# A change to a kernel

A Trainium2 kernel in Tile for eight cores. Each change is traced through the code before it is run; then its result is given, and at the end why.

## The inputs

From the reference program:

~~~python
kernel_name = 'mk_adaln_d1_jaxref_r4_b2df3d'
~~~

The reference program's inputs, by name, type and shape, before any split over the cores:

~~~text
L0_attn_x: bfloat16 [2, 2048, 256]
L0_attn_Wq: bfloat16 [256, 256]
L0_attn_bq: bfloat16 [256]
L0_attn_Aq: bfloat16 [8, 256]
L0_attn_Bq: bfloat16 [256, 8]
L0_attn_Wk: bfloat16 [256, 256]
L0_attn_bk: bfloat16 [256]
L0_attn_Ak: bfloat16 [8, 256]
L0_attn_Bk: bfloat16 [256, 8]
L0_attn_Wv: bfloat16 [256, 256]
L0_attn_bv: bfloat16 [256]
L0_attn_Av: bfloat16 [8, 256]
L0_attn_Bv: bfloat16 [256, 8]
L0_attn_Wo: bfloat16 [256, 256]
L0_attn_bo: bfloat16 [256]
L0_attn_Ao: bfloat16 [8, 256]
L0_attn_Bo: bfloat16 [256, 8]
L0_ffn_gate_w: bfloat16 [8, 256]
L0_ffn_shared_gate: bfloat16 [512, 256]
L0_ffn_shared_up: bfloat16 [512, 256]
L0_ffn_shared_down: bfloat16 [256, 512]
L0_ffn_r_gate: bfloat16 [8, 512, 256]
L0_ffn_r_up: bfloat16 [8, 512, 256]
L0_ffn_r_down: bfloat16 [8, 256, 512]
L0_c: bfloat16 [2, 256]
L0_wmod: bfloat16 [256, 1536]
~~~

## The kernel

This version passes the check below.

~~~python
import numpy as np
import concourse.bass as bass
import concourse.tile as tile
from concourse import mybir
dt = mybir.dt
AF = mybir.ActivationFunctionType
OP = mybir.AluOpType
F32, F16, BF, I32 = dt.float32, dt.float16, dt.bfloat16, dt.int32
KAPPA = 3.6
EPS = 1e-5
SQRT_MAGIC = 532487669.0
NQ = 128
FLOOR = 768
NBS = (3, 2)
def input_shard_spec():
    return {"L0_attn_x": ("core_a", None, None), "L0_c": ("core_a", None)}
def _constants():
    c = np.zeros((128, 4 * 128 + 2), np.float32)
    c[:, 0:128] = np.eye(128)
    for r in range(4):
        a = 32 * r
        c[a : a + 16, 128 + a + 16] = 1.0
        c[a : a + 16, 256 + a : 256 + a + 16] = KAPPA * KAPPA
        c[a + 16, 384 + a : 384 + a + 32] = 1.0
        c[a + 16, 512] = 1.0
        c[a + 16, 513] = -1.0
    return c.astype(mybir.dt.np(BF))
def kernel(tc: tile.TileContext, ins: dict, outs: list) -> None:
    nc = tc.nc
    P = "L0_attn_"
    x_d = ins[P + "x"]
    out_d = outs[0]
    PS = bass.MemoryType.PSUM
    ET = mybir.EngineType
    with (
        nc.allow_low_precision(reason="16-bit operands of matmuls"),
        tc.manual_schedule(),
        tc.tile_pool(name="sb", bufs=1) as sb,
        tc.tile_pool(name="pp", bufs=5) as pp,
        tc.tile_pool(name="psS", bufs=1, space=PS) as psS,
        tc.tile_pool(name="psA", bufs=1, space=PS) as psA,
        tc.tile_pool(name="psM", bufs=2, space=PS) as psM,
    ):
        wk_cm = tc.tile_pool(name="wk", bufs=2)
        wk = wk_cm.__enter__()
        pro_cm = tc.tile_pool(name="pro", bufs=1)
        pro = pro_cm.__enter__()
        cols = [0]
        cost = [0.0]
        def mm(o, lhsT, rhs, **kw):
            n = 1
            for d in rhs.shape[1:]:
                n *= d
            cols[0] += n
            cost[0] += max(67.0, n / 2.4)
            nc.tensor.matmul(o, lhsT, rhs, skip_group_check=True, **kw)
        heat = sb.tile([128, 512], BF, name="heat")
        nc.vector.memset(heat[:], 0.0)
        def warm(n):
            if n > 0:
                t = psM.tile([128, 512], F32, name="warm", tag="m")
                for _ in range(n):
                    mm(t[:], heat[:, 0:128], heat[:], start=True, stop=True)
        pid = nc.sync.partition_id()
        X = [pro.tile([128, 4, 256], BF, name=f"X{j}") for j in range(4)]
        WT = {n: pro.tile([128, 2, 256], BF, name="WT" + n) for n in "kqv"}
        Wo = pro.tile([128, 2, 256], BF, name="Wo")
        pair_of = {"k": ("kq", 0), "q": ("kq", 1), "v": ("vo", 0), "o": ("vo", 1)}
        A2, B2 = {}, {}
        for p2 in ("kq", "vo"):
            A2[p2] = pro.tile([64, 256], BF, name="A2" + p2)
            B2[p2] = pro.tile([128, 2, 2, 32], BF, name="B2" + p2)
            nc.vector.memset(B2[p2][:], 0.0)
        def load_x(j):
            src = x_d[0, bass.ds(((pid + j) % 4) * 512, 512), :]
            nc.sync.dma_start(X[j][:], src.rearrange("(t p) d -> p t d", p=128))
        def load_a(eng, n):
            p2, i = pair_of[n]
            eng.dma_start(A2[p2][32 * i : 32 * i + 8, :], ins[P + "A" + n][:, :])
        def load_b(eng, n):
            p2, i = pair_of[n]
            eng.dma_start(B2[p2][:, :, i, 0:8], ins[P + "B" + n][:, :].rearrange("(t p) c -> p t c", p=128))
        wmod = pro.tile([128, 2, 1536], BF, name="wmod")
        wm_src = ins["L0_wmod"][:, :].rearrange("(t p) c -> p t c", p=128)
        rows = {}
        for n in ("bq", "bv"):
            rows[n] = pro.tile([1, 16, 32], BF, name="row" + n)
            nc.vector.memset(rows[n][:], 0.0)
        def load_row(n):
            nc.gpsimd.dma_start(rows[n][:, :, 0:16], ins[P + n][:].rearrange("(o h d) -> o h d", o=1, d=16))
        tab = sb.tile([128, 514], BF, name="tab")
        nc.gpsimd.dma_start(tab[:], nc.inline_tensor(_constants(), name="cst_tab")[:])
        idb, s1, kmask = tab[:, 0:128], tab[:, 128:256], tab[:, 256:384]
        cc_ = pro.tile([128, 2], BF, name="cc_")
        nc.scalar.dma_start(cc_[:], ins["L0_c"][0, :].rearrange("(t p) -> p t", p=128))
        load_x(0)
        load_b(nc.scalar, "k")
        load_b(nc.scalar, "q")
        nc.scalar.preload_act_table_set("exp_and_others")
        nc.gpsimd.dma_start(wmod[:, :, 0:512], wm_src[:, :, 0:512])
        nc.sync.dma_start_transpose(WT["k"][:], ins[P + "Wk"][:, :])
        nc.sync.dma_start_transpose(WT["q"][:], ins[P + "Wq"][:, :])
        load_a(nc.gpsimd, "k")
        load_a(nc.gpsimd, "q")
        load_row("bq")
        load_b(nc.gpsimd, "v")
        load_b(nc.gpsimd, "o")
        load_a(nc.gpsimd, "v")
        load_a(nc.gpsimd, "o")
        nc.sync.dma_start_transpose(WT["v"][:], ins[P + "Wv"][:, :])
        load_x(1)
        load_x(2)
        load_x(3)
        nc.sync.dma_start(wmod[:, :, 512:1536], wm_src[:, :, 512:1536])
        nc.sync.dma_start(Wo[:], ins[P + "Wo"][:, :].rearrange("(t p) c -> p t c", p=128))
        bq_row = rows["bq"][:].rearrange("o h d -> o (h d)")
        bv_row = rows["bv"][:].rearrange("o h d -> o (h d)")
        bo_bc = pro.tile([128, 256], BF, name="bo_bc")
        gwn = pro.tile([8, 256], BF, name="gwn")
        def load_rest():
            load_row("bv")
            nc.gpsimd.dma_start(bo_bc[:], ins[P + "bo"][:].partition_broadcast(128))
            nc.gpsimd.dma_start(gwn[:], ins["L0_ffn_gate_w"][:, :])
        wgT = sb.tile([128, 2, 4608], BF, name="wgT")
        wuT = sb.tile([128, 2, 4608], BF, name="wuT")
        wdT = sb.tile([128, 4, 2304], BF, name="wdT")
        for dst, rn, sn in ((wgT, "r_gate", "shared_gate"), (wuT, "r_up", "shared_up")):
            nc.sync.dma_start_transpose(dst[:, :, 4096:4608], ins["L0_ffn_" + sn][:, :])
            nc.sync.dma_start_transpose(dst[:, :, 0:4096], ins["L0_ffn_" + rn][:, :, :].rearrange("e f h -> (e f) h"))
        nc.sync.dma_start_transpose(wdT[:, :, 2048:2304], ins["L0_ffn_shared_down"][:, :])
        nc.sync.dma_start_transpose(wdT[:, :, 0:2048], ins["L0_ffn_r_down"][:, :, :].rearrange("e h f -> (e h) f"))
        wkT = pro.tile([128, 2, 16, 32], F16, name="wkT")
        wqT = pro.tile([128, 2, 16, 32], F16, name="wqT")
        wks = pro.tile([128, 2, 16, 32], F16, name="wks", tag="wks")
        for t in (wkT, wqT, wks):
            nc.vector.memset(t[:], 0.0)
        ones = sb.tile([128, 128], BF, name="ones")
        nc.vector.memset(ones[:], 1.0)
        V = [sb.tile([128, 4, 302], BF, name=f"V{j}") for j in range(4)]
        def vh(j):
            return V[j][:, :, 0:288].rearrange("p t (h d) -> p t h d", d=18)
        def v_pad(j, eng):
            eng.memset(vh(j)[:, :, :, 16:18], 1.0)
            eng.memset(V[j][:, :, 288:302], 0.0)
        mhalf = sb.tile([128, 4], F32, name="mhalf")
        nc.gpsimd.memset(mhalf[:], -0.5)
        id16 = sb.tile([128, 128], F16, name="id16")
        nc.vector.tensor_copy(id16[:], idb)
        sgn = sb.tile([128, 2], F32, name="sgn")
        nc.vector.tensor_copy(sgn[:], tab[:, 512:514])
        kone, qneg = sgn[:, 0:1], sgn[:, 1:2]
        selF = sb.tile([128, 128], F32, name="selF")
        th = pro.tile([128, 2], F32, name="th")
        sc2 = pro.tile([128, 2], F16, name="sc2")
        sa = sb.tile([128, 2], F32, name="sa")
        ca1 = sb.tile([128, 2], F32, name="ca1")
        ca2 = sb.tile([128, 2], F32, name="ca2")
        def mod_cols(mp, ms):
            for k, m in enumerate(ms):
                for h in range(2):
                    for t in range(2):
                        nc.tensor.matmul(
                            mp[:, 2 * k + h : 2 * k + h + 1],
                            wmod[:, t, 256 * m + 128 * h : 256 * m + 128 * h + 128],
                            sc2[:, t : t + 1],
                            start=(t == 0),
                            stop=(t == 1),
                            skip_group_check=True,
                        )
        bt = {p2: pro.tile([64, 256], BF, name="bt" + p2) for p2 in ("kq", "vo")}
        def lora_bt(p2, bp):
            for t in range(2):
                mm(bp[:, 128 * t : 128 * t + 128], B2[p2][:, t].rearrange("p n r -> p (n r)"), idb, start=True, stop=True)
            nc.vector.tensor_copy(bt[p2][:], bp)
        def lora(n, o, a_t=None):
            p2, i = pair_of[n]
            rows_ = slice(32 * i, 32 * i + 8)
            for cc in range(2):
                mm(o[:, cc, :], A2[p2][rows_, 128 * cc : 128 * cc + 128], bt[p2][rows_, :], start=True, stop=True, tile_position=(32 * i, 0))
        def w_out(dst, n, o):
            nc.vector.scalar_tensor_tensor(out=dst, in0=o, scalar=2.0, in1=WT[n][:].rearrange("p c (h d) -> p c h d", d=16), op0=OP.mult, op1=OP.add)
        gm = pro.tile([128, 4, 128], F16, name="gm")
        st = pro.tile([128, 16, 6], F32, name="st")
        mv = pro.tile([128, 16, 2], F32, name="mv")
        rs = pro.tile([128, 16], F32, name="rs")
        nm = pro.tile([128, 16], F32, name="nm")
        zt = {}
        def zb(t):
            if t // 4 not in zt:
                zt[t // 4] = pro.tile([128, 4, 256], F16, name="z", bufs=2)
            return zt[t // 4][:, t % 4, :]
        hT = {0: pro.tile([128, 2, 512], F16, name="hT0")}
        def stats(t):
            nc.vector.bn_stats(st[:, t, :], X[t // 4][:, t % 4, :])
            nc.vector.bn_aggr(mv[:, t, :], st[:, t, :])
        def rstd(t0, t1):
            nc.gpsimd.tensor_scalar(out=rs[:, t0:t1], in0=mv[:, t0:t1, 1], scalar1=EPS, scalar2=None, op0=OP.add)
            nc.gpsimd.tensor_tensor(out=rs[:, t0:t1], in0=rs[:, t0:t1], in1=mhalf[:, 0 : t1 - t0], op=OP.pow)
            nc.gpsimd.tensor_scalar(out=nm[:, t0:t1], in0=mv[:, t0:t1, 0], scalar1=-1.0, scalar2=None, op0=OP.mult)
            nc.gpsimd.tensor_mul(nm[:, t0:t1], nm[:, t0:t1], rs[:, t0:t1])
        def norm(t, eng):
            xt = X[t // 4][:, t % 4, :]
            if eng == "act":
                nc.scalar.activation(zb(t), xt, AF.Identity, scale=rs[:, t : t + 1], bias=nm[:, t : t + 1])
            else:
                nc.gpsimd.tensor_scalar(
                    out=zb(t), in0=xt, scalar1=rs[:, t : t + 1], scalar2=nm[:, t : t + 1], op0=OP.mult, op1=OP.add
                )
        def flip(t, tp):
            for cc in range(2):
                nc.tensor.transpose(tp[:, cc, 128 * (t % 4) : 128 * (t % 4) + 128], zb(t)[:, 128 * cc : 128 * cc + 128], id16[:])
        def modulate(j, tp, a, b, act):
            for cc in range(2):
                if act:
                    nc.scalar.activation(hT[j][:, cc, a:b], tp[:, cc, a:b], AF.Identity, scale=ca1[:, cc : cc + 1], bias=sa[:, cc : cc + 1])
                else:
                    nc.vector.tensor_scalar(
                        out=hT[j][:, cc, a:b], in0=tp[:, cc, a:b], scalar1=ca1[:, cc : cc + 1], scalar2=sa[:, cc : cc + 1], op0=OP.mult, op1=OP.add
                    )
        kT = [[sb.tile([128, 512], F16, name=f"kT{g}_{j}") for j in range(4)] for g in range(4)]
        qT = [sb.tile([128, 4, NQ], F16, name=f"qT{c}") for c in range(4)]
        done = set()
        def hw(w, cc, g):
            return w[:, cc, 4 * g : 4 * g + 4, :].rearrange("p h d -> p (h d)")
        def proj_q(c, g0, ng):
            gs = range(g0, g0 + ng)
            qp = psM.tile([128, ng, NQ], F32, name="qp", tag="m")
            for g in gs:
                for cc in range(2):
                    mm(qp[:, g - g0, :], hw(wqT, cc, g), hT[0][:, cc, NQ * c : NQ * c + NQ], start=(cc == 0), stop=False)
                mm(qp[:, g - g0, :], bq_row[:, 128 * g : 128 * g + 128], ones[0:1, 0:NQ], start=False, stop=True)
            qq = pro.tile([128, 4 - g0, NQ], F16, name="qq", tag=f"qq{g0}")[:, 0:ng, :]
            nc.vector.tensor_scalar(out=qq, in0=qp[:], scalar1=0.25, scalar2=None, op0=OP.mult)
            yield 1
            gq = psM.tile([128, ng, NQ], F32, name="gq", tag="m")
            for g in gs:
                mm(gq[:, g - g0, :], gm[:, g, :], qq[:, g - g0, :], start=True, stop=True)
            tq = pro.tile([128, 4 - g0, NQ], BF, name="tq", tag=f"tq{g0}")[:, 0:ng, :]
            nc.vector.tensor_mul(tq, gq[:], qq)
            yield 1
            uq = psM.tile([128, ng, NQ], F32, name="uq", tag="m")
            mm(uq[:], s1, tq, start=True, stop=True)
            mr = pro.tile([128, 4 - g0, NQ], F32, name="mr", tag=f"mr{g0}")[:, 0:ng, :]
            nc.vector.tensor_scalar(
                out=mr.bitcast(I32), in0=uq[:].bitcast(I32), scalar1=0.5, scalar2=SQRT_MAGIC, op0=OP.mult, op1=OP.add
            )
            nc.vector.scalar_tensor_tensor(out=qT[c][:, g0 : g0 + ng, :], in0=mr, scalar=qneg, in1=qq, op0=OP.mult, op1=OP.add)
            done.update(("q", c, g) for g in gs)
            yield 1
        def k_mm(o, g, j):
            for cc in range(2):
                mm(o, hw(wkT, cc, g), hT[j][:, cc, :], start=(cc == 0), stop=(cc == 1))
        def k_out(o, g, j, act):
            if act:
                nc.scalar.activation(kT[g][j][:], o, AF.Identity, bias=kone)
            else:
                nc.vector.tensor_scalar(out=kT[g][j][:], in0=o, scalar1=kone, scalar2=None, op0=OP.add)
            done.add(("k", g, j))
        def proj_k(g, j):
            kp = psM.tile([128, 512], F32, name="kp", tag="m")
            k_mm(kp[:], g, j)
            k_out(kp[:], g, j, False)
            yield 1
        wvT = pro.tile([128, 2, 256], F16, name="wvT")
        def wv_prep():
            wpv = psM.tile([128, 2, 256], F32, name="wpv", tag="m")
            lora_bt("vo", wpv[0:64, 0, :])
            yield 1
            wpv = psM.tile([128, 2, 256], F32, name="wpv", tag="m")
            lora("v", wpv)
            nc.vector.scalar_tensor_tensor(out=wvT[:], in0=wpv[:], scalar=2.0, in1=WT["v"][:], op0=OP.mult, op1=OP.add)
            yield 1
        def proj_v(j):
            for t in (0, 2):
                vp = psM.tile([128, 512], F32, name="vp", tag="m")
                for i in range(2):
                    for cc in range(2):
                        mm(vp[:, 256 * i : 256 * i + 256], hT[j][:, cc, 128 * (t + i) : 128 * (t + i) + 128], wvT[:, cc, :], start=(cc == 0), stop=(cc == 1))
                nc.vector.tensor_copy(vh(j)[:, t : t + 2, :, 0:16], vp[:].rearrange("p (t h d) -> p t h d", t=2, d=16))
                yield 1
            done.add(("v", j))
        def ln(j, eng="pool"):
            t0 = 4 * j
            for t in range(t0, t0 + 4):
                stats(t)
            rstd(t0, t0 + 4)
            for t in range(t0, t0 + 4):
                norm(t, eng)
            yield 0
        def block(j):
            hT[j] = pro.tile([128, 2, 512], F16, name="hT", bufs=2)
            tp = psM.tile([128, 2, 512], F16, name="tp", tag="m", padded_shape=[128, 2, 512])
            for t in range(4 * j, 4 * j + 4):
                flip(t, tp)
            modulate(j, tp, 0, 512, False)
            yield 1
            for g in range(4):
                yield from proj_k(g, j)
            yield from proj_v(j)
        ga_bc = sb.tile([128, 256], F32, name="ga_bc")
        gb_bc = sb.tile([128, 256], F32, name="gb_bc")
        woT = sb.tile([128, 4, 256], F16, name="woT")
        xr = sb.tile([128, 4, 256], F32, name="xr")
        gwT = sb.tile([128, 2, 8], BF, name="gwT")
        sbm = sb.tile([128, 2], F32, name="sbm")
        cb1 = sb.tile([128, 2], F32, name="cb1")
        iota = sb.tile([128, 8], F32, name="iota")
        def gate_bc(dst, m, half):
            g_ = psM.tile([128, 256], F32, name="g_", tag="m")
            for t in range(2):
                mm(g_[:], sc2[:, t : t + 1].to_broadcast([128, 128]), wmod[:, t, 256 * m : 256 * m + 256], start=(t == 0), stop=(t == 1))
            gv = pro.tile([128, 256], F32, name="gv", tag="t256", bufs=3)
            nc.vector.tensor_scalar(out=gv[:], in0=g_[:], scalar1=0.5, scalar2=None, op0=OP.mult)
            sg = pro.tile([128, 256], F32, name="sg", tag="t256", bufs=3)
            one = 0.5 if half else 1.0
            nc.gpsimd.tensor_scalar(out=sg[:], in0=gv[:], scalar1=0.0, scalar2=2.0 * one, op0=OP.is_ge, op1=OP.mult)
            ng = pro.tile([128, 256], F32, name="ng", tag="t256", bufs=3)
            nc.gpsimd.tensor_scalar(out=ng[:], in0=gv[:], scalar1=-1.0, scalar2=0.25, op0=OP.mult, op1=OP.max)
            nc.vector.tensor_tensor(out=ng[:], in0=gv[:], in1=ng[:], op=OP.max)
            nc.vector.scalar_tensor_tensor(out=dst[:], in0=sg[:], scalar=-one, in1=ng[:], op0=OP.add, op1=OP.mult)
        def late():
            for e in range(8):
                nc.gpsimd.memset(iota[:, e : e + 1], float(e))
            Wop = pro.tile([128, 2, 16, 32], BF, name="Wop", tag="wks")
            nc.gpsimd.memset(Wop[:], 0.0)
            nc.gpsimd.tensor_copy(Wop[:, :, :, 0:16], Wo[:].rearrange("p t (h d) -> p t h d", d=16))
            Aop = pro.tile([64, 16, 32], BF, name="Aop")
            nc.gpsimd.memset(Aop[:], 0.0)
            nc.gpsimd.tensor_copy(Aop[32:40, :, 0:16], A2["vo"][32:40, :].rearrange("p (h d) -> p h d", d=16))
            bto = pro.tile([64, 256], BF, name="bto")
            nc.gpsimd.tensor_scalar(out=bto[32:40, :], in0=bt["vo"][32:40, :], scalar1=2.0, scalar2=None, op0=OP.mult)
            mp2 = psM.tile([128, 512], F32, name="mp2", tag="m")
            mod_cols(mp2[:, 0:4], (3, 4))
            nc.vector.tensor_scalar(out=sbm[:], in0=mp2[:, 0:2], scalar1=0.5, scalar2=None, op0=OP.mult)
            nc.vector.tensor_scalar(out=cb1[:], in0=mp2[:, 2:4], scalar1=0.5, scalar2=1.0, op0=OP.mult, op1=OP.add)
            yield 1
            gate_bc(ga_bc, 2, False)
            yield 1
            gate_bc(gb_bc, 5, True)
            yield 1
            for g0 in (0, 2):
                op_ = psM.tile([128, 2, 256], F32, name="op_", tag="m")
                for g in (g0, g0 + 1):
                    for ot in range(2):
                        o = op_[:, g - g0, 128 * ot : 128 * ot + 128]
                        mm(o, Wop[:, ot, 4 * g : 4 * g + 4, :].rearrange("p h d -> p (h d)"), idb, start=True, stop=False)
                        mm(
                            o, Aop[32:40, 4 * g : 4 * g + 4, :].rearrange("p h d -> p (h d)"), bto[32:40, 128 * ot : 128 * ot + 128],
                            start=False, stop=True, tile_position=(32, 0),
                        )
                nc.vector.tensor_mul(woT[:, g0 : g0 + 2, :], op_[:], ga_bc[:].rearrange("p (o c) -> p o c", o=1).to_broadcast([128, 2, 256]))
                yield 1
            bvp = psM.tile([128, 4], F32, name="bvp", tag="m")
            for g in range(4):
                mm(bvp[:, g : g + 1], bv_row[:, 128 * g : 128 * g + 128], ones[0:1, 0:1], start=True, stop=True)
            bvc = pro.tile([128, 4], F16, name="bvc")
            nc.vector.tensor_copy(bvc[:], bvp[:])
            yield 1
            bop = psM.tile([128, 256], F32, name="bop", tag="m")
            for g in range(4):
                mm(bop[:], bvc[:, g : g + 1].to_broadcast([128, 128]), woT[:, g, :], start=(g == 0), stop=(g == 3))
            gbo = pro.tile([128, 256], F32, name="gbo", tag="t256", bufs=3)
            gb1 = pro.tile([128, 256], F32, name="gb1", tag="t256", bufs=3)
            nc.gpsimd.tensor_mul(gb1[:], ga_bc[:], bo_bc[:])
            nc.vector.tensor_add(gbo[:], gb1[:], bop[:])
            for t in range(4):
                nc.gpsimd.tensor_add(xr[:, t, :], X[0][:, t, :], gbo[:])
            yield 1
            gwp = psM.tile([128, 2, 8], BF, name="gwp", tag="m")
            for cc in range(2):
                nc.tensor.transpose(gwp[:, cc, :], gwn[:, 128 * cc : 128 * cc + 128], idb[0:8, 0:8])
            nc.vector.tensor_copy(gwT[:], gwp[:])
            yield 1
        bg = []
        fins = []
        held = [False]
        now = [0]
        ready = {}
        def piece(force):
            while True:
                queue = None
                for q in ([bg] if held[0] else [fins, bg]):
                    if q and (force or ready.get(id(q[0]), 0) <= now[0]):
                        queue = q
                        break
                if queue is None:
                    return False
                gen = queue[0]
                try:
                    tok = next(gen)
                    held[0] = tok == "held"
                    ready[id(gen)] = now[0] + (0 if held[0] else tok)
                    return True
                except StopIteration:
                    queue.pop(0)
                    held[0] = False
                    if not fins and not bg:
                        return False
        def fill(budget):
            now[0] += 1
            c0, n0 = cost[0], cols[0]
            while cost[0] - c0 < budget and piece(False):
                pass
            warm((FLOOR - (cols[0] - n0) + 511) // 512)
        def need(key):
            while key not in done:
                assert piece(True), key
        def drain():
            while piece(True):
                pass
        ov = out_d[:, :, :].rearrange("b (i k p) d -> p (b i) k d", i=4, k=4, p=128)
        def gather(c, mine, wk):
            every = wk.tile([128, 8, 256], BF, name="every", bufs=1)
            with tc.collective(replica_groups=[list(range(8))], shared_outs=[every[:]], sems=1) as cc:
                (recv,) = cc.sems
                cc.remote_dma_broadcast_einops(every[:], mine[:], remote_sem=recv, repeat="R p f -> S p R f")
                cc.wait_inc(recv, 16, acquire=[every[:]])
            for h in range(2):
                eng = nc.scalar if h and c == 3 else nc.sync
                eng.dma_start(ov[:, 4 * h : 4 * h + 4, c, :], every[:, 4 * h : 4 * h + 4, :])
        wide_i = [0]
        def post(c, On, wk, wide):
            nq = NQ
            def ptile(shape, dtype, name):
                if wide:
                    n = int(np.prod(shape[1:]))
                    esz = 2 if dtype in (F16, BF) else 4
                    k = wide_i[0] = (wide_i[0] + 1) % 4
                    if k < 2:
                        t = psS.tile([128, NBS[k] * 2048 // esz], dtype, name=name, tag=f"S{k}")
                    else:
                        t = psM.tile([128, 2048 // esz], dtype, name=name, tag="m")
                    ap = t[0 : shape[0], 0:n]
                    if len(shape) == 3:
                        ap = ap.rearrange("p (a b) -> p a b", a=shape[1])
                    return ap
                return psM.tile(shape, dtype, name=name, tag="m")[:]
            ap = ptile([128, 256], F32, "ap")
            for g in range(4):
                mm(ap, On[g][:], woT[:, g, :], start=(g == 0), stop=(g == 3))
            x1 = wk.tile([128, 256], F32, name="x1")
            nc.vector.tensor_add(x1[:], ap, xr[:, c, :])
            s2 = wk.tile([128, 6], F32, name="s2")
            m2 = wk.tile([128, 2], F32, name="m2")
            r2 = wk.tile([128, 1], F32, name="r2")
            nc.vector.bn_stats(s2[:], x1[:])
            nc.vector.bn_aggr(m2[:], s2[:])
            v2 = wk.tile([128, 1], F32, name="v2")
            nc.vector.tensor_scalar(out=v2[:], in0=m2[:, 1:2], scalar1=EPS, scalar2=None, op0=OP.add)
            nc.gpsimd.tensor_tensor(out=r2[:], in0=v2[:], in1=mhalf[:, 0:1], op=OP.pow)
            z2 = wk.tile([128, 256], F16, name="z2")
            nc.vector.tensor_scalar(out=z2[:], in0=x1[:], scalar1=m2[:, 0:1], scalar2=r2[:, 0:1], op0=OP.subtract, op1=OP.mult)
            yield 3
            tp2 = ptile([128, 2, 128], F16, "tp2")
            h2T = wk.tile([128, 2, nq], F16, name="h2T")
            for cc in range(2):
                nc.tensor.transpose(tp2[:, cc, :], z2[:, 128 * cc : 128 * cc + 128], id16[:])
            for cc in range(2):
                nc.vector.tensor_scalar(
                    out=h2T[:, cc, :], in0=tp2[:, cc, :], scalar1=cb1[:, cc : cc + 1], scalar2=sbm[:, cc : cc + 1], op0=OP.mult, op1=OP.add
                )
            yield 1
            lp = ptile([128, 8], F32, "lp")
            for cc in range(2):
                mm(lp, h2T[:, cc, :], gwT[:, cc, :], start=(cc == 0), stop=(cc == 1))
            lg = wk.tile([128, 8], F32, name="lg")
            nc.vector.tensor_copy(lg[:], lp)
            m8 = wk.tile([128, 8], F32, name="m8")
            nc.vector.max(m8[:], lg[:])
            i8 = wk.tile([128, 8], dt.uint32, name="i8")
            nc.vector.max_index(i8[:], m8[:], lg[:])
            i1 = wk.tile([128, 1], F32, name="i1")
            nc.vector.tensor_copy(i1[:], i8[:, 0:1])
            w9 = wk.tile([128, 9], F16, name="w9")
            nc.vector.tensor_scalar(out=w9[:, 0:8], in0=iota[:], scalar1=i1[:, 0:1], scalar2=None, op0=OP.is_equal)
            sg1 = wk.tile([128, 1], F32, name="sg1")
            nc.scalar.activation(sg1[:], m8[:, 0:1], AF.Tanh, scale=0.5)
            nc.vector.tensor_scalar(out=w9[:, 8:9], in0=sg1[:], scalar1=0.5, scalar2=0.5, op0=OP.mult, op1=OP.add)
            yield 1
            Ar = wk.tile([128, 4, nq], BF, name="Ar")
            As = wk.tile([128, 4, nq], BF, name="As")
            def silu(gu, Ad, f0):
                if wide:
                    g_, u_ = gu[:, 0:2, :], gu[:, 2:4, :]
                else:
                    gc = wk.tile([128, 4, nq], F32, name="gc")
                    nc.vector.tensor_copy(gc[:], gu)
                    g_, u_ = gc[:, 0:2, :], gc[:, 2:4, :]
                t_ = wk.tile([128, 2, nq], F32, name="t_")
                nc.scalar.activation(t_[:], g_, AF.Tanh, scale=0.5)
                gs = wk.tile([128, 2, nq], F32, name="gs")
                if not wide:
                    yield 1 if Ad is As else 2
                nc.vector.scalar_tensor_tensor(out=gs[:], in0=t_[:], scalar=1.0, in1=g_, op0=OP.add, op1=OP.mult)
                nc.vector.tensor_mul(Ad[:, f0 : f0 + 2, :], gs[:], u_)
                if wide:
                    yield 1
            for f0 in (0, 2):
                gu = ptile([128, 4, nq], F32, "gu")
                for k, wt in ((0, wgT), (1, wuT)):
                    for ft in (f0, f0 + 1):
                        for cc in range(2):
                            mm(
                                gu[:, 2 * k + ft - f0, :], wt[:, cc, 4096 + 128 * ft : 4096 + 128 * ft + 128], h2T[:, cc, :],
                                start=(cc == 0), stop=(cc == 1),
                            )
                yield from silu(gu, As, f0)
            M = wk.tile([128, 9, nq], F16, name="M")
            order = [8] + list(range(8))
            for e0 in range(0, 9, 4):
                es = order[e0 : e0 + 4]
                bp_ = ptile([128, 4, nq], F32, "bp_")
                for k, e in enumerate(es):
                    mm(bp_[:, k, :], w9[:, e : e + 1].to_broadcast([128, 128]), id16[:], start=True, stop=True)
                if e0 == 0:
                    nc.vector.tensor_copy(M[:, 8, :], bp_[:, 0, :])
                    nc.vector.tensor_copy(M[:, 0:3, :], bp_[:, 1:4, :])
                else:
                    nc.vector.tensor_copy(M[:, es[0] : es[-1] + 1, :], bp_[:, 0 : len(es), :])
                yield 1
            xs = wk.tile([128, 2, nq], F16, name="xs")
            nc.vector.tensor_mul(xs[:], h2T[:], M[:, 8:9, :].to_broadcast([128, 2, nq]))
            xe = wk.tile([128, 8, 2, nq], F16, name="xe", bufs=1)
            for e in range(8):
                nc.vector.tensor_mul(xe[:, e], xs[:], M[:, e : e + 1, :].to_broadcast([128, 2, nq]))
                if e == 3:
                    yield 1
            for f0 in (0, 2):
                gu = ptile([128, 4, nq], F32, "gu")
                for k, wt in ((0, wgT), (1, wuT)):
                    for ft in (f0, f0 + 1):
                        for e in range(8):
                            for cc in range(2):
                                mm(
                                    gu[:, 2 * k + ft - f0, :], wt[:, cc, 512 * e + 128 * ft : 512 * e + 128 * ft + 128], xe[:, e, cc, :],
                                    start=(e == 0 and cc == 0), stop=(e == 7 and cc == 1),
                                )
                            if e % 4 == 3:
                                yield "held"
                yield from silu(gu, Ar, f0)
            Ae = wk.tile([128, 8, 4, nq], BF, name="Ae", bufs=1)
            for e in range(8):
                nc.vector.tensor_mul(Ae[:, e], Ar[:], M[:, e : e + 1, :].to_broadcast([128, 4, nq]))
                if e == 3:
                    yield 2
            yp = ptile([128, 256], F32, "yp")
            for ft in range(4):
                mm(yp, As[:, ft, :], wdT[:, ft, 2048:2304], start=(ft == 0), stop=False)
            for e in range(8):
                for ft in range(4):
                    mm(yp, Ae[:, e, ft, :], wdT[:, ft, 256 * e : 256 * e + 256], start=False, stop=(e == 7 and ft == 3))
                yield "held"
            t1 = wk.tile([128, 256], F32, name="t1")
            nc.vector.tensor_mul(t1[:], yp, gb_bc[:])
            mine = wk.tile([128, 256], BF, name="mine")
            nc.vector.tensor_add(mine[:], t1[:], x1[:])
            gather(c, mine, wk)
            yield 1
        pend = []
        parity = [1]
        LAG = 2
        def attend(c, units, wk, av, On, budget):
            def finish(g):
                osb = wk.tile([128, NQ], F32, name="osb", bufs=3)
                nc.vector.tensor_copy(osb[:], av[:, g, :])
                yield 1
                dp = psM.tile([128, NQ], F32, name="dp", tag="m")
                mm(dp[:], selF[:], osb[:], start=True, stop=True)
                cols[0] += 3 * NQ
                rec = wk.tile([128, NQ], F32, name="rec")
                nc.vector.reciprocal(rec[:], dp[:])
                on = wk.tile([128, NQ], F16, name="on", bufs=8)
                nc.vector.tensor_mul(on[:], osb[:], rec[:])
                On[g] = on
                yield 1
            seen = set()
            def flush(quad):
                g, j = quad[0][0], quad[0][1]
                need(("v", j))
                for kk in range(4):
                    for (g, j, r, Pt, n) in quad:
                        first = r not in seen if c == 0 else (j == 0 and kk == 0)
                        seen.add(r)
                        nc.tensor.matmul(
                            av[32 * r : 32 * r + 32, g, :],
                            V[j][:, kk, 18 * (4 * g + r) : 18 * (4 * g + r) + 32],
                            Pt[:, n, kk * NQ : (kk + 1) * NQ],
                            start=first,
                            stop=(j == 3 and kk == 3),
                            tile_position=(0, 32 * r),
                            skip_group_check=True,
                        )
                if j == 3:
                    f = finish(g)
                    ready[id(f)] = now[0] + next(f)
                    fins.append(f)
            i = 0
            while i < len(units):
                par = parity[0] = 1 - parity[0]
                us = units[i : i + NBS[par]]
                i += len(us)
                for (g, j, r) in us:
                    need(("q", c, g))
                    need(("k", g, j))
                S = psS.tile([128, NBS[par], 512], F32, name="S", tag=f"S{par}")
                for kk in range(4):
                    for n, (g, j, r) in enumerate(us):
                        nc.tensor.matmul(
                            S[:, n, kk * NQ : (kk + 1) * NQ],
                            kT[g][j][32 * r : 32 * r + 17, kk * 128 : (kk + 1) * 128],
                            qT[c][32 * r : 32 * r + 17, g, :],
                            start=True,
                            stop=True,
                            tile_position=(32 * r, 0),
                            skip_group_check=True,
                        )
                Pt = pp.tile([128, NBS[par], 512], BF, name="Pt", tag=f"P{par}", bufs=3 - par)
                nc.scalar.activation(Pt[:, 0 : len(us), :], S[:, 0 : len(us), :], AF.Exp)
                for n, (g, j, r) in enumerate(us):
                    if r == 0:
                        pend.append((flush, []))
                    pend[-1][1].append((g, j, r, Pt, n))
                    age[len(pend) and id(pend[-1][1])] = now[0]
                while pend and len(pend[0][1]) == 4 and age[id(pend[0][1])] <= now[0] - 2:
                    f, quad = pend.pop(0)
                    f(quad)
                fill(budget)
        age = {}
        T1 = psS.tile([128, 3, 512], F32, name="T1", tag="S0")
        T2 = psS.tile([128, 2, 512], F32, name="T2", tag="S1")
        tp0 = psA.tile([128, 2, 512], F16, name="tp0", tag="av", padded_shape=[128, 2, 512])
        wpk = T1[:, 1, :].rearrange("p (c o) -> p c o", c=2)
        wpq = T1[:, 2, :].rearrange("p (c o) -> p c o", c=2)
        warm(10)
        nc.scalar.activation(th[:], cc_[:], AF.Tanh, scale=0.5)
        nc.vector.scalar_tensor_tensor(out=sc2[:], in0=th[:], scalar=1.0, in1=cc_[:], op0=OP.add, op1=OP.mult)
        stats(0)
        v0 = pro.tile([128, 1], F32, name="v0")
        nc.vector.tensor_scalar(out=v0[:], in0=mv[:, 0, 1:2], scalar1=EPS, scalar2=None, op0=OP.add)
        nc.gpsimd.tensor_tensor(out=rs[:, 0:1], in0=v0[:], in1=mhalf[:, 0:1], op=OP.pow)
        lora_bt("kq", T1[0:64, 0, 0:256])
        lora("k", wpk)
        stats(1)
        lora("q", wpq)
        warm(2)
        w_out(wkT[:, :, :, 0:16], "k", wpk.rearrange("p c (h d) -> p c h d", d=16))
        mod_cols(T2[:, 1, :], (0, 1))
        nc.vector.tensor_scalar(out=zb(0), in0=X[0][:, 0, :], scalar1=mv[:, 0, 0:1], scalar2=rs[:, 0:1], op0=OP.subtract, op1=OP.mult)
        w_out(wqT[:, :, :, 0:16], "q", wpq.rearrange("p c (h d) -> p c h d", d=16))
        nc.vector.tensor_scalar(out=ca1[:], in0=T2[:, 1, 2:4], scalar1=0.5, scalar2=1.0, op0=OP.mult, op1=OP.add)
        nc.vector.tensor_scalar(out=sa[:], in0=T2[:, 1, 0:2], scalar1=0.5, scalar2=None, op0=OP.mult)
        nc.vector.tensor_mul(ca2[:], ca1[:], ca1[:])
        for cc in range(2):
            nc.scalar.activation(wks[:, cc, :, 0:16], wkT[:, cc, :, 0:16], AF.Copy, scale=ca2[:, cc : cc + 1])
        stats(2)
        stats(3)
        rstd(1, 4)
        warm(3)
        flip(0, tp0)
        warm(1)
        modulate(0, tp0, 0, 128, False)
        gp = T2[:, 0, :].rearrange("p (g m) -> p g m", g=4)
        qa, qb = proj_q(0, 0, 2), proj_q(0, 2, 2)
        for g in range(4):
            for cc in range(2):
                mm(gp[:, g, :], hw(wkT, cc, g), hw(wks, cc, g), start=(cc == 0), stop=(cc == 1))
        for t in range(1, 4):
            norm(t, "act")
        next(qa)
        warm(1)
        nc.vector.tensor_mul(gm[:], gp, kmask.rearrange("p (o m) -> p o m", o=1).to_broadcast([128, 4, 128]))
        for t in range(1, 4):
            flip(t, tp0)
        modulate(0, tp0, 128, 512, True)
        next(qa)
        next(qb)
        next(qa)
        T3 = psS.tile([128, 2, 512], F32, name="T3", tag="S1")
        for g in range(2):
            k_mm(T3[:, g, :], g, 0)
        k_out(T3[:, 0, :], 0, 0, True)
        k_out(T3[:, 1, :], 1, 0, True)
        next(qb)
        next(qb)
        v_pad(0, nc.gpsimd)
        wv = wv_prep()
        next(wv)
        for _ in ln(1):
            pass
        next(wv)
        nc.gpsimd.tensor_copy(selF[:], tab[:, 384:512])
        v_pad(1, nc.gpsimd)
        def pads():
            load_rest()
            v_pad(2, nc.gpsimd)
            v_pad(3, nc.gpsimd)
            yield 0
        late_gen = late()
        bg.extend(
            [proj_k(2, 0), proj_k(3, 0), proj_v(0), ln(2), block(1), pads(), ln(3), block(2), block(3), proj_q(1, 0, 4), late_gen]
        )
        by_block = [(g, j, r) for j in range(4) for g in range(4) for r in range(4)]
        by_group = [(g, j, r) for g in range(4) for j in range(4) for r in range(4)]
        for c in range(4):
            av = psA.tile([128, 4, NQ], F32, name="av", tag="av")
            On = {}
            if c == 0:
                attend(0, by_block, wk, av, On, 800.0)
            else:
                attend(c, by_group, wk, av, On, 650.0)
            while pend:
                f, quad = pend.pop(0)
                f(quad)
            if c == 0:
                bg.extend([proj_q(2, 0, 4), proj_q(3, 0, 4), post(c, On, wk, False)])
            else:
                bg.append(post(c, On, wk, c == 3))
        drain()
        pro_cm.__exit__(None, None, None)
        wk_cm.__exit__(None, None, None)
~~~

## The check

Each version is built for the chip and then run in the instruction-level simulator with its race detector on. The run must end, and the outputs must be finite and agree with the reference within bounds. A version can fail by a data race, a semaphore race, a deadlock, NaN or inf, wrong values, a read of memory that it has not written, or a refusal by the build. The simulator fills memory that was never written with NaN and refuses most reads of bytes that still belong to an earlier tile. Tile gives a tile its slot at its first write; tiles of one tag take their slots in the order in which the code first writes them, while other ready work may be reordered; a deadlock over slots is found when the kernel is built. The race detector takes semaphore waits and drains, with what follows from them, as order. Queue order serves between TensorE's matmuls and transposes, except in the row-tile case below; on another engine it does not order a compute instruction's write after an earlier compute instruction's read, whatever the distance. It also counts as data races, when nothing orders them, two engines on one PSUM bank and 32-partition quadrant, reads included; two matmuls from different row tiles of one tiling mode into one bank and quadrant; and two Pool instructions in which different Q7 cores both read or both write the same 16 partitions, the cores being counted from each operand's start partition. A wait on an engine's compute instruction covers its earlier compute instructions. Most reads of SBUF or PSUM bytes last written under another tensor's name are refused, padding included.

## Change 1, to the kernel above

~~~diff
--- before.py
+++ after.py
@@ -10,7 +10,7 @@
 EPS = 1e-5
 SQRT_MAGIC = 532487669.0
 NQ = 128
-FLOOR = 768
+FLOOR = 2048
 NBS = (3, 2)
 def input_shard_spec():
     return {"L0_attn_x": ("core_a", None, None), "L0_c": ("core_a", None)}
@@ -52,15 +52,16 @@
             for d in rhs.shape[1:]:
                 n *= d
             cols[0] += n
-            cost[0] += max(67.0, n / 2.4)
+            cost[0] += n / 1.95
             nc.tensor.matmul(o, lhsT, rhs, skip_group_check=True, **kw)
-        heat = sb.tile([128, 512], BF, name="heat")
+        heat = sb.tile([128, 128], BF, name="heat")
         nc.vector.memset(heat[:], 0.0)
         def warm(n):
             if n > 0:
-                t = psM.tile([128, 512], F32, name="warm", tag="m")
+                t = psM.tile([128, 4, 128], F32, name="warm", tag="m")
+                many = heat[:].rearrange("p (o m) -> p o m", o=1).to_broadcast([128, 4, 128])
                 for _ in range(n):
-                    mm(t[:], heat[:, 0:128], heat[:], start=True, stop=True)
+                    mm(t[:], heat[:], many, start=True, stop=True)
         pid = nc.sync.partition_id()
         X = [pro.tile([128, 4, 256], BF, name=f"X{j}") for j in range(4)]
         WT = {n: pro.tile([128, 2, 256], BF, name="WT" + n) for n in "kqv"}
@@ -397,7 +398,6 @@
                     if not fins and not bg:
                         return False
         def fill(budget):
-            now[0] += 1
             c0, n0 = cost[0], cols[0]
             while cost[0] - c0 < budget and piece(False):
                 pass
@@ -614,17 +614,20 @@
                             tile_position=(32 * r, 0),
                             skip_group_check=True,
                         )
-                Pt = pp.tile([128, NBS[par], 512], BF, name="Pt", tag=f"P{par}", bufs=3 - par)
+                Pt = pp.tile([128, NBS[par], 512], BF, name="Pt", tag=f"P{par}", bufs=3)
                 nc.scalar.activation(Pt[:, 0 : len(us), :], S[:, 0 : len(us), :], AF.Exp)
                 for n, (g, j, r) in enumerate(us):
                     if r == 0:
                         pend.append((flush, []))
                     pend[-1][1].append((g, j, r, Pt, n))
                     age[len(pend) and id(pend[-1][1])] = now[0]
-                while pend and len(pend[0][1]) == 4 and age[id(pend[0][1])] <= now[0] - 2:
-                    f, quad = pend.pop(0)
-                    f(quad)
-                fill(budget)
+                now[0] += 1
+                if par == 0:
+                    fill(budget)
+                else:
+                    while pend and len(pend[0][1]) == 4 and age[id(pend[0][1])] <= now[0] - 3:
+                        f, quad = pend.pop(0)
+                        f(quad)
         age = {}
         T1 = psS.tile([128, 3, 512], F32, name="T1", tag="S0")
         T2 = psS.tile([128, 2, 512], F32, name="T2", tag="S1")
@@ -705,9 +708,9 @@
             av = psA.tile([128, 4, NQ], F32, name="av", tag="av")
             On = {}
             if c == 0:
-                attend(0, by_block, wk, av, On, 800.0)
+                attend(0, by_block, wk, av, On, 1600.0)
             else:
-                attend(c, by_group, wk, av, On, 650.0)
+                attend(c, by_group, wk, av, On, 1350.0)
             while pend:
                 f, quad = pend.pop(0)
                 f(quad)
~~~

### Trace

1. Hunks in order.
 - `FLOOR` goes from 768 to 2048 columns per fill.
 - `cost` becomes `n / 1.95`, with no 67 floor.
 - `heat` shrinks to [128,128]. `warm` writes [128,4,128] F32 in tag "m" of psM, with a stride-0 moving operand.
 - `fill` no longer advances `now`.
 - Tag P1 goes from 2 to 3 slots. `now` advances in `attend`. `fill` runs only at `par == 0`, flushing only at `par == 1` with threshold 3.
 - Budgets become 1600 and 1350.

2. Warm operands. The moving pattern is 128 partitions by [0,4],[1,128], so 512 columns. The output is 4*128*4 = 2048 bytes, one bank. `heat` is fully written by `nc.vector.memset(heat[:], 0.0)` before use. `mm` counts 4*128 = 512. The operand stays within dim 0 for partitions, so it is legal.

3. Could `warm` claim a psM slot while a "held" accumulation keeps another? A held generator gets `ready = now`, so `fill` leaves a held state only on budget. Budget 1350 means at least 2632 columns, above 2048, so the warm count is then zero or less. This closes on the `warm((FLOOR - ...` line.

4. Space. P1 adds 2048 bytes and heat returns 768, net +1280. Summed with 32-byte rounding: sb about 96,320 (wgT, wuT, wdT 55,296; kT 16,384; V 9,728; others); pp 9,216 + 6,144 = 15,360; pro about 54,048; wk about 46,720. The total is about 212,448, against about 208 KiB. It fits, narrowly; hidden builder allocations are not printed.

5. Pt slots. Within one `attend`, iteration 2m holds units 5m..5m+2 and iteration 2m+1 holds 5m+3, 5m+4. There are 26 iterations (the last has one unit), so parity restarts at 0 each time. After the increment, the test `age <= now - 3` means completion at k' allows a flush at the first odd k >= k'+2.
 - P0 tile of iteration 2m: its last quad ends by unit 5m+5, iteration 2m+2, flushed by 2m+5. Its slot is wanted at 2m+6. In time.
 - P1 tile of 2m+1: last quad ends by 5m+7, also flushed by 2m+5, wanted at 2m+7. In time.
 At the end of each c the leftover `pend` is flushed. No cycle over Pt.

6. osb (3 slots), c = 0. Quads 12, 13, 14 flush at iterations 23, 25, 25 and quad 15 at the end. The finish of quad 12 is ready at now = 25 and runs in the fill of iteration 24, so its osb is read before quad 15's copy. Three remain. At c = 1 `need(("q", 1, 0))` forces pieces, fins first, so all four On exist. This closes.

7. The fill count is halved: 13 per c instead of 26. Since `ready` is `now + tok` and `now` moves by 2 between fills, a generator yielding 1 or 2 advances one step per fill. Does background work still keep pace with tiles of limited slots? The tight one is `on`, `bufs=8`, four per c, read only by `ap` at the start of `post(c)`.

8. Progress up to post(0). At iteration 23 of c = 0, `need(("v", 3))` ends block 3 and starts proj_q(1); step two falls in fill 24, step three is forced at c = 1. Number the fills of c = 1 as F0..F12, c = 2 as F13..F25, c = 3 as F26..F38.
 - F0: proj_q(1) ends, late step 1. Its eight yields take F0..F7.
 - F8..F10: proj_q(2). F11..F13: proj_q(3).
 - F14: post(0) emits `ap`.
 c = 2's first `on` (number 9) comes at F18, after F14, so it gets c = 0's slot.

9. post(0) by hand. `yield 3` skips F15. F16 tp2, F17 lp, F18 and F19 shared gu, F20..F22 the three bp_, F23 xe. A held chunk is 8 matmuls of 128: 1024/1.95 = 525, so a fill takes three (525, 1050, 1575). The first routed gu has 8 chunks: F24, F25, F26, then silu's `yield 2`. The second: F27, F28, F29. F30 is the first half of Ae. F31: yp with As and e = 0 (1050), then e = 1. F32: e = 2..4. F33: e = 5..7. F34: gather. F35: post(0) ends and post(1) emits its `ap`.

10. c = 3's first finish. Quad 3 of `by_group` completes with unit 15 at iteration 6 (units 15..17), so it flushes at iteration 9 and is ready for the fill of iteration 10, which is F31. `held` is false after F30, and `[fins, bg]` puts fins first. So `on = wk.tile(..., bufs=8)` number 13 is written by `nc.vector.tensor_mul(on[:], osb[:], rec[:])` at F31.
 The eight slots then hold On of c = 1 (5..8) and c = 2 (9..12). The readers of 5..8 are `mm(ap, On[g][:], woT...)` in post(1), emitted at F35.

11. Does any force bring post(1) earlier? In c = 3, `need(("q", 3, g))` was met at F13, and every k and v key since c = 0. `piece(True)` is therefore not entered until `drain()`. The margin is four fills in the wrong direction; one step of error in step 8 does not repair it.

12. Consequence in written order, as `tc.manual_schedule()` suggests. VectorE's multiply for `on` 13 waits for post(1)'s `ap` matmuls. On VectorE behind it stand the remaining Ae multiplies; TensorE's yp matmuls need them and stand before post(1)'s `ap`. VectorE waits for TensorE and TensorE for VectorE. The Trainium skill states ScalarE and VectorE queues are strict FIFO and matmuls start in program order, so neither passes its blocked head. If the scheduler may move ready work past the blocked multiply, F35 is reachable: osb has 3 slots and rec 2, enough for the finishes at F31 and F34. The printed lines do not settle how far a manual schedule permits that.

13. Other places. The PSUM tags and semaphores are unaltered, and added slots only relax waits, so no new race or wrong bytes appear. Missing On keys: post(1) starts long after its finishes, and post(2) and post(3) run in `drain`, where fins go first.

14. Forecast: the first fault expected is a slot cycle over the eight `on` buffers, found at build, in c = 3 at its first finished group. The remaining doubt is scheduler reordering and, to a lesser extent, the narrow SBUF total.

Verdict before the run: it deadlocks (chance of passing: 17 in 100).

### Result

The version deadlocked.

~~~text
concourse.bass_interp.DeadlockException: Deadlock detected!
Tile on_3241 (needed by I-3242, InstTensorTensor from kernel.py::573) is waiting for a slot of tag 'on' (without tag= or offset=, a tile's tag is its name) of pool 'wk' (bufs=8); all of that tag's slots are held by on_1595, on_1765, on_1950, on_2097, on_2380, on_2565, on_2744, on_2939.
If the tiles on a line above must be live at the same time, raise bufs= for their tag or give some of them another tag.
Core 0, ins I-3243, InstTensorTensor from kernel.py::543 deadlocked waiting for instruction I-3242, InstTensorTensor from kernel.py::573 to start in instruction I-3243
Core 0, ins I-3244, InstTensorTensor from kernel.py::543 deadlocked waiting for instruction I-3243, InstTensorTensor from kernel.py::543 to start in instruction I-3244
Core 0, ins I-3245, InstTensorTensor from kernel.py::543 deadlocked waiting for instruction I-3244, InstTensorTensor from kernel.py::543 to start in instruction I-3245
Core 0, ins I-3310, InstMatmult from kernel.py::56 deadlocked waiting for instruction I-3243, InstTensorTensor from kernel.py::543 to complete in instruction I-3310
Core 0, ins I-3311, InstMatmult from kernel.py::56 deadlocked waiting for instruction I-3243, InstTensorTensor from kernel.py::543 to complete in instruction I-3311
Core 0, ins I-3311, InstMatmult from kernel.py::56 deadlocked waiting for instruction I-3310, InstMatmult from kernel.py::56 to start in instruction I-3311
Core 0, ins I-3312, InstMatmult from kernel.py::56 deadlocked waiting for instruction I-3311, InstMatmult from kernel.py::56 to start in instruction I-3312
Core 0, ins I-3313, InstMatmult from kernel.py::56 deadlocked waiting f
~~~

## Trying a fix

Steps 10 to 12 found it: on_3241 is number 13, I-3242 its multiply at line 573; I-3243 to I-3245 are Ae multiplies behind it, and I-3310 a yp matmul. Twelve slots cover the three live groups of four; one-slot t1 pays the 1024 bytes.

~~~diff
--- before.py
+++ after.py
@@ -551,5 +551,5 @@
                     mm(yp, Ae[:, e, ft, :], wdT[:, ft, 256 * e : 256 * e + 256], start=False, stop=(e == 7 and ft == 3))
                 yield "held"
-            t1 = wk.tile([128, 256], F32, name="t1")
+            t1 = wk.tile([128, 256], F32, name="t1", bufs=1)
             nc.vector.tensor_mul(t1[:], yp, gb_bc[:])
             mine = wk.tile([128, 256], BF, name="mine")
@@ -570,5 +570,5 @@
                 rec = wk.tile([128, NQ], F32, name="rec")
                 nc.vector.reciprocal(rec[:], dp[:])
-                on = wk.tile([128, NQ], F16, name="on", bufs=8)
+                on = wk.tile([128, NQ], F16, name="on", bufs=12)
                 nc.vector.tensor_mul(on[:], osb[:], rec[:])
                 On[g] = on
~~~

Numbers 13 to 16 need only the slots of numbers 1 to 4, which post(0) released at F14. Four more `on` slots cost 1024 bytes and dropping one `t1` slot returns 1024, so the SBUF total is unchanged. Each `t1` is written and read by adjacent VectorE instructions, so its reuse closes no cycle. `osb` needs at most two of its three slots in c = 3. A fault hidden behind this deadlock is the remaining risk. Chance of passing: 87 in 100.

The patched version passed the check.

The run confirms that twelve `on` slots with a one-slot `t1` build and compute rightly; the patched version was not run on a chip. It cures the fault and keeps every line of the change. It gives up the second `t1` slot, so one post's multiply into `t1` waits for the previous post's add. The run prints neither the fill numbers behind F14 nor how many `osb` slots are occupied.

## Why change 1 failed

A slot of `on` is free again only after the `ap` matmuls of its block's `post`, and `fins` is served before `bg` while nothing is held, so in this manual schedule eight slots suffice only if neither those matmuls nor any ahead of them on TensorE wait for VectorE work behind the reusing `finish`'s write. Tile keeps first writes of a tag in code order, and the message shows VectorE's `Ae` multiply waiting behind the blocked write and TensorE's matmuls waiting for that multiply, so the `ap` matmuls of post(1) that would free the slot are never reached. Before the change, a fill on each iteration kept the posts far enough ahead for eight slots.

On a chip. The build stops while the instructions are being ordered, so no program exists and nothing reaches a chip.

The trace in hindsight. The forecast before the run was right, by the real cause. Steps 7 to 12 decided it. Two steps left a point open. Step 4's narrow space total is unchanged in the patched version, which fits. Step 12's doubt, whether the scheduler may move work past the blocked multiply, is settled by the result: the `Ae` multiply behind it waits for it to start. The fill numbers in steps 8 to 11 are not confirmed by the message, which does not print them.

To carry over. When a change alters how often or in what order interleaved work is served, recount whether each reader that frees a slot is still issued before the writer that reuses it, for every tag of limited slots.
